# A change to a kernel

A Trainium2 kernel in raw Bass. Each change is traced through the code before it is run; then its result is given, and at the end why.

## The inputs

From the reference program:

~~~python
kernel_name = 'mk_adj_ffn_d2_adj_r2_2003b8'
~~~

The reference program's inputs, by name, type and shape:

~~~text
x: float32 [4096, 128]
adj: float32 [4096, 4096]
L0_gnn_gat_W: float32 [3, 128, 128]
L0_gnn_gat_a: float32 [3, 256, 1]
L0_gnn_edge_Wih: float32 [384, 128]
L0_gnn_edge_Whh: float32 [384, 128]
L0_gnn_edge_bih: float32 [384]
L0_gnn_edge_bhh: float32 [384]
L0_gnn_node_Wih: float32 [384, 128]
L0_gnn_node_Whh: float32 [384, 128]
L0_gnn_node_bih: float32 [384]
L0_gnn_node_bhh: float32 [384]
L0_ffn_Wr: float32 [128, 8]
L0_ffn_W1s: float32 [128, 512]
L0_ffn_b1s: float32 [512]
L0_ffn_W2s: float32 [512, 128]
L0_ffn_b2s: float32 [128]
L0_ffn_W1p: float32 [8, 128, 512]
L0_ffn_b1p: float32 [8, 512]
L0_ffn_W2p: float32 [8, 512, 128]
L0_ffn_b2p: float32 [8, 128]
L1_gnn_W1: float32 [128, 16]
L1_gnn_W2: float32 [16, 128, 128]
L1_gnn_b: float32 [16, 128]
L1_ffn_Wg: float32 [128, 8]
L1_ffn_bg: float32 [8]
L1_ffn_bias: float32 [8]
L1_ffn_W1: float32 [8, 128, 256]
L1_ffn_b1: float32 [8, 256]
L1_ffn_W2: float32 [8, 256, 128]
L1_ffn_b2: float32 [8, 128]
~~~

## The kernel

This version passes the check below. Parts that the changes do not touch are left out, as marked.

~~~python
import math
from contextlib import ExitStack
import concourse.bass as bass
from concourse import mybir
F32, BF16, FP16 = mybir.dt.float32, mybir.dt.bfloat16, mybir.dt.float16
I32, I16, F8 = mybir.dt.int32, mybir.dt.int16, mybir.dt.float8e4
BYTES = {F32: 4, BF16: 2, FP16: 2, I32: 4, I16: 2, F8: 1}
ALU = mybir.AluOpType
ACT = mybir.ActivationFunctionType
AX = mybir.AxisListType.X
ROP = bass.bass_isa.ReduceOp
ds = bass.ds
P = 128
N = 4096
NT = N // P
CH = 512
NC = N // CH
# ... lines 18 to 21 left out
CW = 1024
NW = N // CW
TS = 4
AS = 4
# ... lines 26 to 28 left out
QT = 8
LEVEL = 64
KL = 21
STEP = 55.5
SHIFT = 713.0 / 64.0
PART = KL * HEADS
# ... lines 35 to 41 left out
EPS = 1e-5
SLOPE = 0.2
K1 = 16
NE = 8
FFN0 = (9, 4)
FFN1 = (8, 2)
C_ID, C_OFF, C_ONE, C_SD, C_SC, C_KK, C_PR, C_SG, C_AV, C_ST, C_END = (
# ... lines 49 to 51 left out
def build(nc, a, out):
    with ExitStack() as ctx:
        base = (nc.sbuf_base + 63) // 64 * 64
        KB = 1024
        small = [base]
        R = base + 6 * KB
        def sb(name, shape, dt, kb=None):
            size = BYTES[dt] * math.prod(shape[1:])
            if kb is None:
                off = small[0]
                small[0] = (off + size + 63) // 64 * 64
                assert small[0] <= R
            else:
                off = R + int(kb * KB)
            return nc.alloc_sbuf_tensor_at(name, shape, dt, offset=off)
# ... lines 67 to 78 left out
        ident, offd = cst[:, C_ID:C_ID + P], cst[:, C_OFF:C_OFF + P]
# ... lines 80 to 83 left out
        mean = cst[:, C_AV:C_AV + P]
# ... lines 85 to 91 left out
        stat = sb("stat", [P, 6, NT], F32)
        zero = sb("zero", [P, CH], BF16)
        xT = sb("xT", [P, N], F32, 0)
# ... lines 95 to 102 stand in the diff
        uvr = sb("uvr", [P, NT, 6], F32, 59)
        keep = sb("keep", [P, NT * N], F8, 0)
        Ar = [sb(f"Ar{i}", [P, N], F32, 128 + 16 * i) for i in range(MS)]
# ... lines 106 to 141 left out
        KR = sb("KR", [P, HEADS, N], I16, 100)
        RD = sb("RD", [P, HEADS, RB], F32, 124)
        esP = sb("esP", [P, HEADS, N], F32, 136)
        esT = esP[:, 0, :]
# ... lines 146 to 151 stand in the diff
        gZ = [sb(f"gZ{i}", [P, CH], F32, 44 + 2 * i) for i in range(2)]
        gM = [sb(f"gM{i}", [P, CH], F32, 48 + 2 * i) for i in range(2)]
        gU = [sb(f"gU{i}", [P, CH], F32, 52 + 2 * i) for i in range(2)]
        Wr = sb("Wr", [P, NE], F32, 62.25)
# ... lines 156 to 162 left out
        fWs = [sb(f"fWs{i}", [P, 18 * KB // 4], F32, 64 + 18 * i) for i in range(2)]
        fB1 = sb("fB1", [P, 36], F32, 100)
        fB2 = sb("fB2", [P, 9], F32, 100.5)
        hTp = [sb(f"hTp{i}", [P, N], BF16, 101 + 8 * i) for i in range(2)]
# ... lines 167 to 169 left out
        fW = [[sb(f"fW{i}{j}", [P, 18 * KB // 4], BF16, 162 + 18 * i + 9 * j) for j in range(2)]
              for i in range(2)]
        hidp = [sb(f"hidp{i}", [P, 2, CW], BF16, 64 + 4 * i) for i in range(9)]
        bw2f = sb("bw2f", [P, K1 * P], F32, 64)
        bw2 = [sb(f"bw2{i}", [P, K1 * P], BF16, 72 + 4 * i) for i in range(2)]
        bw1 = sb("bw1", [P, K1], F32, 80)
        bw1b = [sb(f"bw1b{i}", [P, K1], BF16, 80.25 + .25 * i) for i in range(2)]
# ... lines 177 to 179 left out
        h3b = [sb(f"h3b{i}", [P, N], BF16, 84 + 8 * i) for i in range(2)]
        prod = [sb(f"prod{i}", [P, P, K1], F32, 100 + 8 * i) for i in range(2)]
        nodek = sb("nodek", [P, NT, K1], F32, 116)
# ... lines 183 to 188 left out
        psum = ctx.enter_context(nc.psum_tensor("psum", [P, NC, CH], F32))
        flat = psum[:, :, :].rearrange("p b c -> p (b c)")
# ... lines 191 to 197 left out
        def S(*names):
            return [sem(n) for n in names]
        cst_in, x_in, gat_in, spilled = S("cst_in", "x_in", "gat_in", "spilled")
# ... lines 201 to 207 stand in the diff
        neg_rows, neg_tot, nsign_ok, x_sum, x_in2, x_mask, x_diag = S(
            "neg_rows", "neg_tot", "nsign_ok", "x_sum", "x_in2", "x_mask", "x_diag")
        range_l, range_g, groups_ok, frac_ok, wm_ok = S(
# ... lines 211 to 224 left out
        gbr_ok, g_in, g_ps, g_gate, g_nin, g_tanh, g_new, g_scaled, g_used, dve_upd, seen = S(
            "gbr_ok", "g_in", "g_ps", "g_gate", "g_nin", "g_tanh", "g_new", "g_scaled", "g_used", "dve_upd", "seen")
        r_in, r_ps, r_sel, r_exp, r_tr, r_mk8, r_out = S(
            "r_in", "r_ps", "r_sel", "r_exp", "r_tr", "r_mk8", "r_out")
        up_done, act_done, down_done, y_used = [S(f"{n}_0", f"{n}_1") for n in
# ... lines 230 to 236 stand in the diff
            "b_x_hi", "b_x")
        l_in = S("l_in0", "l_in1", "l_in2", "l_in3")
        l_hi, l_lo, l_mm, l_add = S("l_hi", "l_lo", "l_mm", "l_add")
# ... lines 240 to 245 stand in the diff
        block = ctx.enter_context(nc.Block())
        @block.sync
        def _(sp):
            sp.dma_start(cst[:, :], a["consts"]).then_inc(cst_in, 16)
            sp.dma_start(xT[:, :], a["xT"]).then_inc(x_in, 16)
# ... lines 251 to 254 left out
            for n in range(MS, NT):
                if n == NT // 2:
                    sp.wait_ge(ln_done, 2)
                    sp.dma_start(hT_d, hT[:, :]).then_inc(spilled, 16)
# ... lines 259 to 283 left out
            sp.dma_start(hT[:, :], hT_d).then_inc(th_in, 16)
# ... lines 285 to 298 left out
            for s in range(TS):
                sp.wait_ge(t_out[s], nsign * (16 * NT // TS) + 16)
# ... lines 301 to 306 stand in the diff
            with sp.Fori(0, NRB) as rb:
                with sp.Fori(0, nsign) as sg:
# ... lines 309 to 326 left out
            def ffn_loads(k, nE, nF):
                if k == 1:
                    sp.wait_ge(l_mm, NT + 4)
                for name, tile in (("Wr", Wr[:, :]), ("rb", rb2[:, :, :]),
                                   ("W1", fWs[0][:, 0:nE * nF * P]), ("W2", fWs[1][:, 0:nE * nF * P]),
                                   ("B1", fB1[:, 0:nE * nF]), ("B2", fB2[:, 0:nE])):
# ... lines 333 to 340 left out
                def weights(q, e):
                    sp.dma_start(mB[e][:, :], mk_d[k][e, ds(q * CW, CW)].partition_broadcast(P)).then_inc(mB_in[e // 2], 16)
# ... lines 343 to 373 left out
        def _(pool):
# ... lines 375 to 396 left out
            for rb in range(NRB):
                with pool.Fori(0, nsign) as sg:
                    for lo, hi in ((0, rb * TPB), (rb * TPB, rb * TPB + TPB), (rb * TPB + TPB, NT)):
                        if lo == hi:
                            continue
                        with pool.Fori(lo // AS, hi // AS) as i:
                            for s in range(AS):
# ... lines 404 to 408 left out
                                else:
                                    pool.sem_inc(a_prep, 1)
                                pool.wait_ge(a_hi, n + 1)
                if rb > 0:
                    head_sums(rb - 1)
# ... lines 414 to 434 stand in the diff
                pool.wait_ge(b_prod_d, n + 3)
                pool.wait_ge(b_sum, n + 1)
                pool.tensor_tensor(halves[s][:, :, :], prod[s][:, :, 0:K1 // 2], prod[s][:, :, K1 // 2:],
                                   ALU.add).then_inc(b_half, 1)
            def split_x(n, s):
                hi = Xb[0][:, ds(n, 1), :].rearrange("p o f -> p (o f)")
                pool.wait_ge(b_x_hi, n + 1)
                pool.tensor_tensor(Xb[1][:, ds(n, 1), :].rearrange("p o f -> p (o f)"), xf[s][:, :], hi,
                                   ALU.subtract).then_inc(b_x, 1)
            pool.sem_inc(b_half, 2)
            pool.sem_inc(b_x, 2)
# ... lines 446 to 453 left out
        def ln_scalar(act):
# ... lines 455 to 463 left out
            def deviation(hf):
                act.wait_ge(ln_var, hf + 1)
                nc.scalar.activation(stat[:, 3, 16 * hf:16 * hf + 16], stat[:, 2, 16 * hf:16 * hf + 16],
                                     ACT.Sqrt).then_inc(ln_std, 1)
            def turned_back(hf):
                act.wait_ge(ln_back, hf + 1)
                nc.scalar.activation(hT[:, hf * N // 2:(hf + 1) * N // 2], flat[:, hf * N // 2:(hf + 1) * N // 2],
                                     ACT.Copy).then_inc(ln_done, 1)
# ... lines 472 to 479 left out
            negative(3)
            negative(4)
# ... lines 482 to 497 stand in the diff
            act.wait_ge(nsign_ok, 1)
            nsign = act.value_load(nsg[0:1, 0:1], min_val=1, max_val=2)
# ... lines 500 to 561 left out
            def gates(n, s):
                act.wait_ge(g_ps, n + 1)
                act.wait_ge(g_new, n + 1)
# ... lines 565 to 568 left out
            def candidate(n, s):
                act.wait_ge(g_nin, n + 3)
# ... lines 571 to 575 left out
                    candidate(2 * q + s, s)
# ... lines 577 to 592 stand in the diff
                    act.wait_ge(act_done[k], q * (nE * nF) + 2 + j + 1)
                    act.wait_ge(down_done[k], q * nE + (j - ring) // nF + hold + 1)
                    nc.scalar.activation(hidp[j % ring][:, 0, :], hid[j % HB][:, :],
                                         ACT.Copy).then_inc(hid_hi[k], 1)
                def hidden(q, j):
                    act.wait_ge(hid_lo[k], q * (nE * nF) + j + 1)
                    act.wait_ge(up_done[k], q * (nE * nF) + j + 1)
                    nc.scalar.activation(hid[j % HB][:, :], flat[:, j % 2 * CW:j % 2 * CW + CW], func,
                                         bias=fB1[:, j:j + 1]).then_inc(act_done[k], 1)
                    if j % 2:
                        high(q, j - 1)
                        if k == 1:
                            high(q, j)
                for j in range(HB):
                    hidden(0, j)
                act.wait_ge(r_sel, 3 * k + 2)
                nc.scalar.activation(rs[:, 3, :], rs[:, 2, :], ACT.Exp).then_inc(r_exp, 1)
                for b in range(4):
                    act.wait_ge(r_tr, 4 * k + b + 1)
                    half = N // 2 + b % 2 * (N // 4)
                    nc.scalar.activation(mk8[:, b * N // 4:(b + 1) * N // 4], flat[0:NE, half:half + N // 4],
                                         ACT.Copy).then_inc(r_mk8, 1)
                with act.Fori(0, NW - 1) as q:
                    for j in range(HB, nE * nF):
                        hidden(q, j)
                    for j in range(HB):
# ... lines 619 to 635 stand in the diff
                act.wait_ge(b_ps, n + 1)
                act.wait_ge(b_half, n + 1)
                for k in range(K1 // 2):
# ... lines 639 to 642 left out
            def high_x(n, s):
                act.wait_ge(b_sum, n + 3)
                nc.scalar.activation(Xb[0][:, ds(n, 1), :].rearrange("p o f -> p (o f)"), xf[s][:, :],
                                     ACT.Copy).then_inc(b_x_hi, 1)
# ... lines 647 to 655 left out
            with act.Fori(0, NT // 4) as i:
                for s in range(4):
# ... lines 658 to 664 stand in the diff
                for t in range(16 * hf, 16 * hf + 16):
                    last = nc.tensor.transpose(flat[:, t * P:(t + 1) * P], xT[:, t * P:(t + 1) * P], ident)
                last.then_inc(ln_turned, 1)
            for hf in range(2):
                pe.wait_ge(ln_normed, hf + 1)
# ... lines 670 to 697 stand in the diff
            pe.wait_ge(x_in, 16)
            ln_tensor(pe)
            pe.wait_ge(gat_in, 32)
            pe.wait_ge(ln_done, 2)
# ... lines 702 to 712 left out
            for b in range(2):
                nc.tensor.matmul(psum[:, b, 0:288], zero[:, 0:P], zero[:, 0:288], start=True, stop=False,
                                 skip_group_check=True)
# ... lines 716 to 737 left out
            def levels(mask, w, done):
                for q in range(NC):
                    last = nc.tensor.matmul(psum[:, q, :], w,
                                            mask(q * CH, CH), start=False, stop=False,
                                            skip_group_check=True)
                last.then_inc(done, 1)
            with pe.Fori(0, groups) as g:
                pe.wait_ge(lv_ind, 24 * g + 1)
                for q in range(NC):
                    nc.tensor.matmul(psum[:, q, :], zero[:, 0:P], zero[:, :], start=True, stop=False,
                                     skip_group_check=True)
                for t in range(NT):
                    if t % QT == 0:
                        pe.wait_ge(lv_w, 4 * g + t // QT + 1)
                        nc.tensor.matmul(psum[:, 0, 0:1], zero[:, 0:P], zero[:, 0:1], start=False, stop=False,
                                         skip_group_check=True)
# ... lines 754 to 758 left out
                nc.tensor.matmul(psum[:, 0, 0:1], zero[:, 0:P], zero[:, 0:1], start=False, stop=False,
                                 skip_group_check=True).then_inc(lv_all, 1)
# ... lines 761 to 781 left out
            def attend(rb, m, s):
# ... lines 783 to 787 left out
                for h in (HEADS, 0, 1, 2):
# ... lines 789 to 796 left out
                    hi = Ahi[s % AS][:, :] if h == HEADS else ph[s % 2][:, h, :]
                    lo = Alo[s % AS][:, :] if h == HEADS else pl[s % 2][:, h, :]
# ... lines 799 to 804 left out
            for rb in range(NRB):
                for s in range(AU):
                    attend(rb, 0, s)
# ... lines 808 to 814 stand in the diff
                for s in range(2):
                    src = (nsT, esT)[s][:, nlast(q)]
                    hh = hT[:, nlast(q)]
                    pe.wait_ge(g_nin, 2 * q + s + 1)
# ... lines 819 to 824 left out
                                         start=False, stop=True)
# ... lines 826 to 842 stand in the diff
                        j = e * nF + f
                        pe.wait_ge(act_done[k], q * (nE * nF) + j + 1)
                        for w, (x, y) in enumerate(parts):
# ... lines 846 to 850 left out
                def down(q, e):
                    pe.wait_ge(y_used[k], q * nE + e + (2 if nE % 2 and e == 0 else 1))
                    for f in range(nF):
                        j = e * nF + f
                        pe.wait_ge(hid_lo[k], q * (nE * nF) + HB + j + 1)
                        for w, (x, y) in enumerate(parts):
                            for b in range(2):
                                last = nc.tensor.matmul(psum[:, 4 + e % 2 * 2 + b, :],
                                                        fW[1][x][:, j * P:(j + 1) * P],
                                                        hidp[j % ring][:, y, b * CH:b * CH + CH],
                                                        start=(f == 0 and w == 0), stop=(f == nF - 1 and w == 2))
                    last.then_inc(down_done[k], 1)
                pe.wait_ge(r_sel, 3 * k + 1)
# ... lines 864 to 869 stand in the diff
                    last = nc.tensor.transpose(flat[0:NE, N // 2 + t % 16 * P:N // 2 + t % 16 * P + P],
                                               s1[:, t, :], ident)
# ... lines 872 to 874 left out
                with pe.Fori(0, NW - 1) as q:
                    for e in range(nE):
                        up(q + (e + lag) // nE, (e + lag) % nE)
                        down(q, e)
                for e in range(nE):
# ... lines 880 to 900 stand in the diff
                    n = 2 * i + s
# ... lines 902 to 911 left out
            pe.wait_ge(b_in, 64)
            nc.tensor.matmul(psum[:, 0, 0:P], bw1T[:, :], bb[:, :], start=True, stop=True).then_inc(b_node, 1)
            pe.wait_ge(b_node_ok, 2)
            for q in range(NC):
                nc.tensor.matmul(psum[:, q, :], wb[:, :], hT[:, q * CH:(q + 1) * CH], start=True, stop=False,
                                 skip_group_check=True)
            pe.wait_ge(b_x, NT + 2)
            pe.sem_inc(l_mm, 4)
            with pe.Fori(0, NT // 4) as i:
                for s in range(4):
# ... lines 922 to 924 left out
                    for w, mv in ((0, A4hi), (0, A4lo), (1, A4hi)):
                        for q in range(NC):
                            last = nc.tensor.matmul(psum[:, q, :], Xb[w][:, ds(n, 1), :].rearrange("p o f -> p (o f)"),
# ... lines 928 to 934 stand in the diff
            V = nc.vector
            c = Chain(dve, dve_steps)
            def inverse_root(t):
                c.link(V.reciprocal(stat[:, 4, t], stat[:, 3, t]))
                c.link(V.tensor_tensor(stat[:, 5, t], stat[:, 4, t], stat[:, 4, t], ALU.mult))
                c.link(V.tensor_tensor(stat[:, 5, t], stat[:, 5, t], stat[:, 2, t], ALU.mult))
                c.link(V.tensor_scalar(stat[:, 5, t], stat[:, 5, t], -0.5, 1.5, ALU.mult, ALU.add))
                return V.tensor_tensor(stat[:, 4, t], stat[:, 4, t], stat[:, 5, t], ALU.mult)
# ... lines 943 to 950 left out
            def ln_vector():
                def centred(hf):
                    t = slice(16 * hf, 16 * hf + 16)
                    ps = flat[:, hf * N // 2:(hf + 1) * N // 2].rearrange("p (t f) -> p t f", f=P)
                    dve.wait_ge(ln_turned, hf + 1)
                    c.link(V.tensor_reduce(stat[:, 0, t], ps, AX, ALU.add))
                    c.link(V.tensor_scalar(stat[:, 1, t], stat[:, 0, t], 1.0 / P, None, ALU.mult))
                    V.tensor_tensor(hn[:, t, :], ps, stat[:, 1, t].unsqueeze(2).to_broadcast([P, 16, P]),
                                    ALU.subtract).then_inc(ln_centred, 1)
                def variance(hf):
                    t = slice(16 * hf, 16 * hf + 16)
                    dve.wait_ge(ln_squared, hf + 1)
                    c.link(V.tensor_reduce(stat[:, 0, t], sq[:, :, :], AX, ALU.add))
                    V.tensor_scalar(stat[:, 2, t], stat[:, 0, t], 1.0 / P, EPS, ALU.mult, ALU.add).then_inc(ln_var, 1)
                def normed(hf):
                    t = slice(16 * hf, 16 * hf + 16)
                    dve.wait_ge(ln_std, hf + 1)
                    dve.wait_ge(ln_var, hf + 1)
                    dve.wait_ge(ln_centred, hf + 1)
                    c.link(inverse_root(t))
                    V.tensor_tensor(hn[:, t, :], hn[:, t, :], stat[:, 4, t].unsqueeze(2).to_broadcast([P, 16, P]),
                                    ALU.mult).then_inc(ln_normed, 1)
# ... lines 973 to 979 left out
                variance(1)
# ... lines 981 to 1005 stand in the diff
            ln_vector()
# ... lines 1007 to 1013 left out
            ps = psum[:, 1, 0:6 * NT].rearrange("p (t x) -> p t x", x=6)
# ... lines 1015 to 1090 left out
            def level_weights(l, sg, g, cap, exp, last):
                rows = QT * HEADS
# ... lines 1093 to 1100 left out
                def weighted(k):
                    th = slice(sg * NT * HEADS + k * rows, sg * NT * HEADS + (k + 1) * rows)
                    high = lw[:, QT * k:QT * k + QT, 0:PART]
# ... lines 1104 to 1119 left out
            with dve.Fori(0, groups) as g:
# ... lines 1121 to 1149 left out
                def gathered(q):
                    c_q = slice(q * CH, (q + 1) * CH)
# ... lines 1152 to 1163 left out
            with dve.Fori(0, nsign) as sg:
                def scaled(t, s):
                    dve.wait_ge(t_ps, sg * NT + t + 1)
                    dve.wait_ge(t_lo, sg * NT + t + 1)
                    V.scalar_tensor_tensor(
                        out=tf[s][:, :, :], in0=psum[:, s, :].rearrange("p (h f) -> p h f", f=P),
                        scalar=sgn[:, ds(sg, 1)],
                        in1=wm4[:, ds(sg * NT + t, 1), :].rearrange("p o h -> p (o h)").unsqueeze(2)
                        .to_broadcast([P, HEADS + 1, P]),
                        op0=ALU.mult, op1=ALU.mult).then_inc(t_mul, 1)
                def low(t, s):
                    dve.wait_ge(t_hi, sg * NT + t + 1)
                    V.tensor_tensor(tb[s][:, :, 1, :], tf[s][:, :, :], tb[s][:, :, 0, :],
                                    ALU.subtract).then_inc(t_lo, 1)
# ... lines 1178 to 1194 left out
            def weighted_parts(rb, m, s):
# ... lines 1196 to 1204 left out
                V.tensor_tensor(pl[s % 2][:, :, :], ss[s % 2][:, :, :],
                                Alo[s % AS][:, :].unsqueeze(1).to_broadcast([P, HEADS, RB]), ALU.mult).then_inc(a_pl, 1)
# ... lines 1207 to 1215 left out
            for rb in range(NRB):
# ... lines 1217 to 1219 left out
                        evacuate(rb - 1)
                with dve.Fori(1, nsign * (NT // AU)) as m:
# ... lines 1222 to 1228 stand in the diff
            dve.sem_inc(g_nin, 2)
            dve.sem_inc(g_new, 2)
            def reset(q, s, n):
                gc = Chain(dve, dve_gru, n)
                dve.wait_ge(g_new, n + 1)
# ... lines 1234 to 1237 left out
                V.tensor_tensor(gM[s][:, :], gM[s][:, :], psum[:, 4 * s + 2, :], ALU.add).then_inc(g_nin, 1)
            def update(q, s, n):
                gc = Chain(dve, dve_upd, 2 * n)
                dve.wait_ge(g_tanh, n + 1)
                dve.wait_ge(g_used, n + 1)
                gc.link(V.tensor_tensor(gU[s][:, :], hT[:, nlast(q)], gM[s][:, :], ALU.subtract))
                gc.link(V.tensor_tensor(gU[s][:, :], gU[s][:, :], gZ[s][:, :], ALU.mult))
                V.tensor_tensor(gU[s][:, :], gU[s][:, :], gM[s][:, :], ALU.add).then_inc(g_new, 1)
# ... lines 1246 to 1253 left out
            def ffn_vector(k, nE, nF):
                fsem, per = (dve_ffn0, dve_ffn1)[k], 2 * NE + (nE - NE)
                credits, hold, ring, lag = 2, (3, 4)[k], (9, 8)[k], (1, 2)[k]
# ... lines 1257 to 1268 stand in the diff
                for r, sel in enumerate((s1, s2)):
                    c.link(V.tensor_reduce(rs[:, r, :], lg[:, :, :], AX, ALU.max))
                    c.link(V.tensor_tensor(rq[:, :, :], lg[:, :, :], rs[:, r, :].unsqueeze(2).to_broadcast(T),
# ... lines 1272 to 1279 left out
                V.tensor_tensor(rs[:, 2, :], rs[:, 1, :], rs[:, 0, :], ALU.subtract).then_inc(r_sel, 1)
                dve.wait_ge(r_exp, k + 1)
                c.link(V.tensor_scalar(rs[:, 5, :], rs[:, 3, :], 1.0, None, ALU.add))
                c.link(V.reciprocal(rs[:, 6, :], rs[:, 5, :]))
                c.link(V.tensor_tensor(rs[:, 7, :], rs[:, 6, :], rs[:, 3, :], ALU.mult))
# ... lines 1285 to 1290 stand in the diff
                        dve.wait_ge(down_done[k], q * nE + (j - ring) // nF + hold + 1)
                        V.tensor_copy(hidp[j % ring][:, 0, :], hid[j % HB][:, :]).then_inc(hid_hd, 1)
                    def lo(j):
                        if k == 1:
                            dve.wait_ge(hid_hi[k], q * (nE * nF) + j + 1)
                        elif j % 2:
                            dve.wait_ge(hid_hd, q * (nE * nF // 2) + j // 2 + 1)
                        else:
                            dve.wait_ge(hid_hi[k], q * (nE * nF // 2) + j // 2 + 1)
                        V.tensor_tensor(hidp[j % ring][:, 1, :], hid[j % HB][:, :], hidp[j % ring][:, 0, :],
                                        ALU.subtract).then_inc(hid_lo[k], 1)
                    for j in range(e * nF, (e + 1) * nF, 2):
                        if k == 0:
                            hi(j + 1)
                        lo(j)
                        lo(j + 1)
                def weighted(q, e, f):
                    xq, p = xT[:, wide(q)], e - (nE - NE)
# ... lines 1309 to 1319 left out
                    dve.sem_inc(y_used[k], 1)
# ... lines 1321 to 1327 left out
                for e in range(lag):
                    high(0, e)
# ... lines 1330 to 1344 stand in the diff
            def products(n, s):
                dve.wait_ge(b_ps, n + 1)
                dve.wait_ge(b_half, n + 1)
                V.tensor_tensor(prod[s][:, :, K1 // 2:].rearrange("p f k -> p k f"),
                                psum[:, 4 * s + 2:4 * s + 4, :].rearrange("p b (k f) -> p (b k) f", f=P),
                                nodek[:, ds(n, 1), K1 // 2:].rearrange("p o k -> p (o k)").unsqueeze(2)
                                .to_broadcast([P, K1 // 2, P]), ALU.mult).then_inc(b_prod_d, 1)
# ... lines 1352 to 1363 left out
            dve.wait_ge(b_node, 2)
            V.tensor_copy(wb[:, :], psum[:, 0, 0:P]).then_inc(b_node_ok, 1)
            with dve.Fori(0, NT // 4) as i:
                for s in range(4):
                    dve.wait_ge(l_hi, 4 * i + s + 1)
                    dve.wait_ge(l_mm, 4 * i + s + 1)
                    V.tensor_tensor(A4lo[s][:, :], A4[s][:, :], A4hi[s][:, :], ALU.subtract).then_inc(l_lo, 1)
            dve.wait_ge(l_mm, NT + 4)
            for q in range(NC):
                xq = xT[:, q * CH:(q + 1) * CH]
# ... lines 1374 to 1380 stand in the diff
    import concourse.bacc as bacc
    from concourse import mybir as mb
    from concourse.bass_utils import run_bass_kernel_spmd as run
    g = {k: np.asarray(v) for k, v in inputs.items()}
# ... lines 1385 to 1395 left out
    for h in range(HEADS):
        for part in range(2):
            rows = slice(part * PART + h * KL, part * PART + (h + 1) * KL)
# ... lines 1399 to 1403 left out
    consts[:, C_KK:C_KK + KL] = np.arange(KL)
    consts[:, C_PR:C_PR + NE] = NE - np.arange(NE)
    consts[:, C_SG], consts[:, C_SG + 1] = 1, -1
# ... lines 1407 to 1412 stand in the diff
        "gatWT": g[p0 + "gat_W"].transpose(2, 0, 1).reshape(P, -1),
        "gatA": g[p0 + "gat_a"].reshape(HEADS, 2, P).transpose(2, 0, 1),
        "gruW": np.stack([g[p0 + n].T for n in ("edge_Wih", "edge_Whh", "node_Wih", "node_Whh")], 1),
        "gruB": np.stack([tiles_last(g[p0 + n], 3) for n in ("edge_bih", "edge_bhh", "node_bih", "node_bhh")], 1),
# ... lines 1417 to 1443 left out
~~~

## The check

Each version is built for the chip and then run in the instruction-level simulator with its race detector on. The run must end, and the outputs must be finite and agree with the reference within bounds. A version can fail by a data race, a semaphore race, a deadlock, NaN or inf, wrong values, a read of memory that it has not written, or a refusal by the build. The simulator fills memory that was never written with NaN and refuses most reads of bytes that still belong to an earlier tile.

## Change 1, to the kernel above

~~~diff
--- before.py
+++ after.py
@@ -95,8 +95,7 @@
         hT = sb("hT", [P, N], F32, 16)
         hn = sb("hn", [P, NT, P], F32, 32)
         sq = sb("sq", [P, NT // 2, P], F32, 48)
-        hc = sb("hc", [P, N], F32, 32)
-        sqT = [sb(f"sqT{i}", [P, CH], F32, kb) for i, kb in enumerate((48, 50, 120, 122))]
+        sqT = [sb(f"sqT{i}", [P, CH], F32, kb) for i, kb in enumerate((32, 34, 36, 38))]
         gwTt = sb("gwTt", [P, HEADS * P], F32, 56)
         ga = sb("ga", [P, HEADS, 2], F32, 58)
         wa = sb("wa", [P, 2, HEADS], F32, 58.25)
@@ -146,6 +145,7 @@
         nsT = sb("nsT", [P, N], F32, 184)
         dB = sb("dB", [P, N], F32, 104)
         gruW = sb("gruW", [P, 4, 3 * P], F32, 56)
+        centre = sb("centre", [P, P], F32, 200.75)
         gruB = sb("gruB", [P, 4, 3], F32, 62)
         gbr = sb("gbr", [P, 2, 2], F32, 62.125)
         gR = [sb(f"gR{i}", [P, CH], F32, 40 + 2 * i) for i in range(2)]
@@ -201,7 +201,7 @@
         dve_steps, dve_lv, dve_ffn0, dve_gru, dve_ffn1 = S("dve_steps", "dve_lv", "dve_ffn0", "dve_gru", "dve_ffn1")
         ln_turned, ln_centred, ln_squared, ln_var, ln_std, ln_normed, ln_back, ln_done = S(
             "ln_turned", "ln_centred", "ln_squared", "ln_var", "ln_std", "ln_normed", "ln_back", "ln_done")
-        lt_mean, lt_centred, lt_squared, lt_sum = S("lt_mean", "lt_centred", "lt_squared", "lt_sum")
+        lt_centred, lt_squared, lt_copied, lt_sum = S("lt_centred", "lt_squared", "lt_copied", "lt_sum")
         uv_ps, uv_ok = S("uv_ps", "uv_ok")
         m_in = S("m_in0", "m_in1", "m_in2", "m_in3")
         m_diag, m_mask, m_neg, m_sum = S("m_diag", "m_mask", "m_neg", "m_sum")
@@ -230,7 +230,7 @@
                                                 ("up_done", "act_done", "down_done", "y_used")]
         hid_hi, hid_lo = [S(f"{n}_0", f"{n}_1") for n in ("hid_hi", "hid_lo")]
         hid_hd, = S("hid_hd")
-        fw_hi, fh_hi, f_lo = S("fw_hi", "fh_hi", "f_lo")
+        fw_hi, fw_lo, fh_hi, f_lo = S("fw_hi", "fw_lo", "fh_hi", "f_lo")
         mB_in = S("mB_in0", "mB_in1", "mB_in2", "mB_in3")
         b_in, b_hi, b_split, b_w_lo, b_ps, b_node, b_node_ok, b_prod_a, b_prod_d, b_half, b_sum, b_x_hi, b_x = S(
             "b_in", "b_hi", "b_split", "b_w_lo", "b_ps", "b_node", "b_node_ok", "b_prod_a", "b_prod_d", "b_half", "b_sum",
@@ -240,6 +240,7 @@
         out_done, = S("out_done")
         def nlast(q):
             return ds(q * CH, CH)
+        LNB = 3
         turn = [(t + NT // 2) % NT for t in range(NT)]
         def wide(q):
             return ds(q * CW, CW)
@@ -301,6 +302,7 @@
                 sp.sem_inc(seen, 1)
             sp.dma_start(gruW[:, :, :], a["gruW"]).then_inc(g_in, 16)
             sp.dma_start(gruB[:, :, :], a["gruB"]).then_inc(g_in, 16)
+            sp.dma_start(centre[:, :], a["centre"]).then_inc(g_in, 16)
             sp.wait_ge(rden_ok, 1)
             sp.dma_start(rden_d.rearrange("i (a b) -> (i a) b", b=P), den96[:, :]).then_inc(rden_out, 16)
             sp.wait_ge(rden_out, 16)
@@ -414,21 +416,33 @@
             head_sums(NRB - 1)
             pool.wait_ge(x_in, 64)
             pool.sem_inc(g_used, 2)
-            with pool.Fori(0, NC) as q:
-                for s in range(2):
-                    n = 2 * q + s
-                    pool.wait_ge(g_new, n + 3)
-                    pool.sem_inc(seen, 1)
-                    pool.tensor_tensor(gU[s][:, :], gU[s][:, :], dB[:, nlast(q)], ALU.mult).then_inc(g_scaled, 1)
-                    pool.wait_ge(g_scaled, n + 1)
-                    pool.wait_ge(g_used, n + 2)
-                    pool.sem_inc(seen, 1)
-                    pool.tensor_tensor(xT[:, nlast(q)], xT[:, nlast(q)], gU[s][:, :], ALU.add).then_inc(g_used, 1)
+            def weighted_in(lo, hi):
+                with pool.Fori(lo, hi) as q:
+                    for s in range(2):
+                        n = 2 * q + s
+                        pool.wait_ge(g_new, n + 3)
+                        pool.sem_inc(seen, 1)
+                        pool.tensor_tensor(gU[s][:, :], gU[s][:, :], dB[:, nlast(q)], ALU.mult).then_inc(g_scaled, 1)
+                        pool.wait_ge(g_scaled, n + 1)
+                        pool.wait_ge(g_used, n + 2)
+                        pool.sem_inc(seen, 1)
+                        pool.tensor_tensor(xT[:, nlast(q)], xT[:, nlast(q)], gU[s][:, :], ALU.add).then_inc(g_used, 1)
+            half = FFN0[0] * FFN0[1] * P // 2
+            weighted_in(0, 3)
+            pool.wait_ge(r_in, 96)
+            pool.tensor_copy(fW[0][0][:, 0:2 * half], fWs[0][:, 0:2 * half]).then_inc(fw_hi, 1)
+            weighted_in(3, 5)
+            pool.wait_ge(fw_hi, 1)
+            pool.tensor_tensor(fW[0][1][:, 0:half], fWs[0][:, 0:half], fW[0][0][:, 0:half], ALU.subtract).then_inc(fw_lo, 1)
+            weighted_in(5, 7)
+            pool.tensor_tensor(fW[0][1][:, half:2 * half], fWs[0][:, half:2 * half], fW[0][0][:, half:2 * half],
+                               ALU.subtract).then_inc(fw_lo, 1)
+            weighted_in(7, NC)
             def bilinear_weights():
                 pool.wait_ge(b_hi, 1)
+                pool.tensor_tensor(bw1b[1][:, :], bw1[:, :], bw1b[0][:, :], ALU.subtract).then_inc(b_w_lo, 1)
+                pool.wait_ge(b_hi, 5)
                 pool.tensor_tensor(bw2[1][:, :], bw2f[:, :], bw2[0][:, :], ALU.subtract).then_inc(b_w_lo, 1)
-                pool.wait_ge(b_hi, 2)
-                pool.tensor_tensor(bw1b[1][:, :], bw1[:, :], bw1b[0][:, :], ALU.subtract).then_inc(b_w_lo, 1)
             bilinear_weights()
             def halve(n, s):
                 pool.wait_ge(b_prod_a, n + 3)
@@ -482,16 +496,24 @@
             turned_back(1)
             for n in range(5, NT):
                 negative(n)
-        def lt_scalar(act, k, between=lambda: None):
-            for q in range(NC):
+        def lt_scalar(act, k, high):
+            def squared(q):
                 act.wait_ge(lt_centred, NC * k + q + 1)
                 if q >= 4:
                     act.wait_ge(lt_sum, NC * k + q - 3)
-                nc.scalar.activation(sqT[q % 4][:, :], hc[:, q * CH:(q + 1) * CH],
-                                     ACT.Square).then_inc(lt_squared, 1)
-            between()
-            act.wait_ge(ln_var, 3 + k)
-            nc.scalar.activation(stat[:, 3, :], stat[:, 2, :], ACT.Sqrt).then_inc(ln_std, 1)
+                nc.scalar.activation(sqT[q % 4][:, :], psum[:, q % LNB, :], ACT.Square).then_inc(lt_squared, 1)
+                nc.scalar.activation(hT[:, q * CH:(q + 1) * CH], psum[:, q % LNB, :], ACT.Copy).then_inc(lt_copied, 1)
+            for b in range(NC // 2):
+                squared(2 * b)
+                squared(2 * b + 1)
+                act.wait_ge(ln_var, 3 + 4 * k + b)
+                nc.scalar.activation(stat[:, 3, 8 * b:8 * b + 8], stat[:, 2, 8 * b:8 * b + 8],
+                                     ACT.Sqrt).then_inc(ln_std, 1)
+                if b:
+                    high(2 * b - 2)
+                    high(2 * b - 1)
+            high(NC - 2)
+            high(NC - 1)
         @block.scalar
         def _(act):
             ln_scalar(act)
@@ -577,16 +599,22 @@
             gates(2 * NC - 1, 1)
             candidate(2 * NC - 2, 0)
             candidate(2 * NC - 1, 1)
-            def ffn_weights(k, nE, nF):
-                act.wait_ge(r_in, 96 * (k + 1))
-                for i in range(2):
-                    nc.scalar.activation(fW[i][0][:, 0:nE * nF * P], fWs[i][:, 0:nE * nF * P],
+            def ffn_rows(k, nE, nF):
+                half = nE * nF * P // 2
+                def weights(i, p):
+                    act.wait_ge(r_in, 96 * (k + 1))
+                    nc.scalar.activation(fW[i][0][:, p * half:(p + 1) * half], fWs[i][:, p * half:(p + 1) * half],
                                          ACT.Copy).then_inc(fw_hi, 1)
-            def ffn_scalar(k, nE, nF, func):
-                for q in range(NC):
+                def high(q):
                     act.wait_ge(ln_done, 3 + NC * 2 * k + q)
                     nc.scalar.activation(hTp[0][:, q * CH:(q + 1) * CH], hT[:, q * CH:(q + 1) * CH],
                                          ACT.Copy).then_inc(fh_hi, 1)
+                    if k == 1 and q in (2, 3):
+                        weights(0, q - 2)
+                    if q in (4, 5):
+                        weights(1, q - 4)
+                return high
+            def ffn_scalar(k, nE, nF, func):
                 act.sem_inc(act_done[k], 2)
                 ring, hold = (9, 8)[k], (3, 4)[k]
                 def high(q, j):
@@ -619,17 +647,18 @@
                         hidden(q + 1, j)
                 for j in range(HB, nE * nF):
                     hidden(NW - 1, j)
-            ffn_weights(0, *FFN0)
-            lt_scalar(act, 0)
+            lt_scalar(act, 0, ffn_rows(0, *FFN0))
             ffn_scalar(0, *FFN0, ACT.Gelu)
-            lt_scalar(act, 1)
-            act.wait_ge(b_in, 64)
-            nc.scalar.activation(bw2[0][:, :], bw2f[:, :], ACT.Copy).then_inc(b_hi, 1)
-            nc.scalar.activation(bw1b[0][:, :], bw1[:, :], ACT.Copy).then_inc(b_hi, 1)
-            for q in range(NC):
+            def bilinear_rows(q):
+                if q == 0:
+                    act.wait_ge(b_in, 64)
+                    nc.scalar.activation(bw1b[0][:, :], bw1[:, :], ACT.Copy).then_inc(b_hi, 1)
                 act.wait_ge(ln_done, 3 + NC + q)
                 nc.scalar.activation(h3b[0][:, q * CH:(q + 1) * CH], hT[:, q * CH:(q + 1) * CH],
                                      ACT.Copy).then_inc(b_hi, 1)
+                if q == 2:
+                    nc.scalar.activation(bw2[0][:, :], bw2f[:, :], ACT.Copy).then_inc(b_hi, 1)
+            lt_scalar(act, 1, bilinear_rows)
             act.wait_ge(b_node_ok, 1)
             act.sem_inc(b_prod_a, 2)
             def scaled_products(n, s):
@@ -658,7 +687,7 @@
                     act.wait_ge(l_in[s], i * 16 + 16)
                     act.wait_ge(l_mm, 4 * i + s + 1)
                     nc.scalar.activation(A4hi[s][:, :], A4[s][:, :], ACT.Copy).then_inc(l_hi, 1)
-            lt_scalar(act, 2, lambda: ffn_weights(1, *FFN1))
+            lt_scalar(act, 2, ffn_rows(1, *FFN1))
             ffn_scalar(1, *FFN1, ACT.Relu)
         def ln_tensor(pe):
             for hf in range(2):
@@ -670,28 +699,47 @@
                 for t in range(16 * hf, 16 * hf + 16):
                     last = nc.tensor.transpose(flat[:, t * P:(t + 1) * P], hn[:, t, :], ident)
                 last.then_inc(ln_back, 1)
-        def lt_tensor(pe, k):
-            for q in range(NC):
-                if k == 0:
-                    pe.wait_ge(g_nin, 2 * NC + (1 if q < 4 else 2))
-                    pe.wait_ge(g_used, 2 * q + 4)
-                if k == 2:
-                    pe.wait_ge(l_add, q + 1)
-                nc.tensor.matmul(psum[:, q, :], mean, xT[:, q * CH:(q + 1) * CH], start=True,
-                                 stop=True).then_inc(lt_mean, 1)
-            for q in range(NC):
+        def lt_tensor(pe, k, ready, banks, rows):
+            def centred(q):
+                ready(q)
+                if q >= LNB:
+                    pe.wait_ge(lt_copied, NC * k + q - LNB + 1)
+                nc.tensor.matmul(psum[:, q % LNB, :], centre[:, :], xT[:, q * CH:(q + 1) * CH], start=True,
+                                 stop=True).then_inc(lt_centred, 1)
+            def variance(q):
                 pe.wait_ge(lt_squared, NC * k + q + 1)
+                if q == 0:
+                    banks()
+                if q % 2 == 0 and q:
+                    pe.wait_ge(ln_var, 2 + 4 * k + q // 2)
                 for t in range(4):
-                    last = nc.tensor.matmul(psum[:, 0, 4 * q + t:4 * q + t + 1], sqT[q % 4][:, t * P:(t + 1) * P],
+                    last = nc.tensor.matmul(psum[:, 7, 4 * q + t:4 * q + t + 1], sqT[q % 4][:, t * P:(t + 1) * P],
                                             mean[:, 0:1], start=(q == 0 and t == 0), stop=True,
                                             skip_group_check=True)
                 last.then_inc(lt_sum, 1)
-            pe.wait_ge(ln_normed, 3 + k)
-            for t in range(NT):
-                last = nc.tensor.transpose(flat[:, t * P:(t + 1) * P], stat[:, 4, t:t + 1].to_broadcast([P, P]),
-                                           ident)
-                if t % 4 == 3:
-                    last.then_inc(ln_back, 1)
+            def spread(q):
+                pe.wait_ge(ln_normed, 3 + 4 * k + q // 2)
+                if q >= LNB:
+                    pe.wait_ge(ln_done, 2 + NC * k + q - LNB + 1)
+                for t in range(4 * q, 4 * q + 4):
+                    last = nc.tensor.transpose(psum[:, 4 + q % LNB, t % 4 * P:t % 4 * P + P],
+                                               stat[:, 4, t:t + 1].to_broadcast([P, P]), ident)
+                last.then_inc(ln_back, 1)
+            centred(0)
+            centred(1)
+            for b in range(NC // 2):
+                variance(2 * b)
+                variance(2 * b + 1)
+                if 2 * b + 2 < NC:
+                    centred(2 * b + 2)
+                    centred(2 * b + 3)
+                if b:
+                    rows(2 * b - 2)
+                    rows(2 * b - 1)
+                spread(2 * b)
+                spread(2 * b + 1)
+            rows(NC - 2)
+            rows(NC - 1)
         @block.tensor
         def _(pe):
             pe.wait_ge(cst_in, 16)
@@ -808,7 +856,7 @@
                 with pe.Fori(1, nsign * (NT // AU)) as m:
                     for s in range(AU):
                         attend(rb, m, s)
-            pe.wait_ge(g_in, 32)
+            pe.wait_ge(g_in, 48)
             pe.wait_ge(ns_out, 2 * NRB)
             pe.wait_ge(es_out, HEADS * NRB)
             with pe.Fori(0, NC) as q:
@@ -826,17 +874,23 @@
                     nc.tensor.matmul(psum[:, 4 * s + 2, :], gruW[:, 2 * s, 2 * P:], src, start=True, stop=True)
                     nc.tensor.matmul(psum[:, 4 * s + 3, :], gruW[:, 2 * s + 1, 2 * P:], hh, start=True,
                                      stop=True).then_inc(g_ps, 1)
+            def routed(k):
+                def rows(q):
+                    if q == 0:
+                        pe.wait_ge(r_in, 96 * (k + 1))
+                    pe.wait_ge(ln_done, 3 + NC * 2 * k + q)
+                    for t in range(4 * q, 4 * q + 4):
+                        last = nc.tensor.matmul(psum[:, 3, NE * t:NE * t + NE], hT[:, t * P:(t + 1) * P], Wr[:, :],
+                                                start=(t == 0), stop=True, skip_group_check=True)
+                    if q == NC - 1:
+                        last.then_inc(r_ps, 1)
+                return rows
             def ffn_tensor(k, nE, nF):
                 ring, hold, lag = (9, 8)[k], (3, 4)[k], (1, 2)[k]
-                pe.wait_ge(r_in, 96 * (k + 1))
-                for t in range(NT):
-                    if t % 4 == 0:
-                        pe.wait_ge(ln_done, 3 + NC * 2 * k + t // 4)
-                    last = nc.tensor.matmul(psum[:, 0, NE * t:NE * t + NE], hT[:, t * P:(t + 1) * P], Wr[:, :],
-                                            start=(t == 0), stop=True, skip_group_check=True)
-                last.then_inc(r_ps, 1)
                 pe.sem_inc(down_done[k], hold)
-                pe.wait_ge(f_lo, (NC + 2) * (k + 1))
+                pe.wait_ge(f_lo, (NC + 1) * k + NC + k)
+                if k == 0:
+                    pe.wait_ge(fw_lo, 2)
                 parts = ((0, 0), (0, 1), (1, 0))
                 def up(q, e):
                     for f in range(nF):
@@ -864,6 +918,7 @@
                 for e in range(lag):
                     up(0, e)
                 pe.wait_ge(r_sel, 3 * k + 3)
+                pe.wait_ge(f_lo, (NC + 1) * k + NC + k + 1)
                 for t in range(NT):
                     if t in (16, 24):
                         pe.wait_ge(r_mk8, 4 * k + t // 8 - 1)
@@ -880,21 +935,29 @@
                     if e + lag < nE:
                         up(NW - 1, e + lag)
                     down(NW - 1, e)
-            lt_tensor(pe, 0)
+            def updated(q):
+                if q == 0:
+                    pe.wait_ge(g_nin, 2 * NC + 1)
+                pe.wait_ge(g_used, 2 * q + 4)
+            lt_tensor(pe, 0, updated, lambda: pe.wait_ge(g_nin, 2 * NC + 2), routed(0))
             ffn_tensor(0, *FFN0)
-            pe.wait_ge(y_used[0], NW * FFN0[0] + 2)
-            pe.wait_ge(dve_ffn0, NW * (2 * NE + 1))
-            lt_tensor(pe, 1)
+            def weighed(q):
+                if q == 0:
+                    pe.wait_ge(y_used[0], NW * FFN0[0] + 2)
+                    pe.wait_ge(dve_ffn0, NW * (2 * NE + 1))
+            def nodes(q):
+                if q == 0:
+                    pe.wait_ge(b_w_lo, 1)
+                pe.wait_ge(b_split, q + 1)
+                for t in range(4 * q, 4 * q + 4):
+                    for w, (x, y) in enumerate(((0, 0), (0, 1), (1, 0))):
+                        last = nc.tensor.matmul(psum[:, 3, K1 * t:K1 * t + K1], h3b[x][:, t * P:(t + 1) * P],
+                                                bw1b[y][:, :], start=(t == 0 and w == 0), stop=True,
+                                                skip_group_check=True)
+                if q == NC - 1:
+                    last.then_inc(b_node, 1)
+            lt_tensor(pe, 1, weighed, lambda: None, nodes)
             pe.wait_ge(b_w_lo, 2)
-            for t in range(NT):
-                if t % 4 == 0:
-                    pe.wait_ge(b_split, t // 4 + 1)
-                    pe.wait_ge(ln_done, 2 + 2 * NC)
-                for w, (x, y) in enumerate(((0, 0), (0, 1), (1, 0))):
-                    last = nc.tensor.matmul(psum[:, 0, K1 * t:K1 * t + K1], h3b[x][:, t * P:(t + 1) * P],
-                                            bw1b[y][:, :], start=(t == 0 and w == 0), stop=True,
-                                            skip_group_check=True)
-            last.then_inc(b_node, 1)
             pe.wait_ge(b_node_ok, 1)
             with pe.Fori(0, NT // 2) as i:
                 for s in range(2):
@@ -928,7 +991,7 @@
                                                     mv[s][:, q * CH:(q + 1) * CH], start=False, stop=False,
                                                     skip_group_check=True)
                     last.then_inc(l_mm, 1)
-            lt_tensor(pe, 2)
+            lt_tensor(pe, 2, lambda q: pe.wait_ge(l_add, q + 1), lambda: pe.wait_ge(l_add, 7), routed(1))
             ffn_tensor(1, *FFN1)
         @block.vector
         def _(dve):
@@ -981,25 +1044,29 @@
                 mask(3)
                 normed(1)
                 mask(4)
-            def low_weights(k, nE, nF):
-                for i in range(2):
-                    dve.wait_ge(fw_hi, 2 * k + i + 1)
-                    V.tensor_tensor(fW[i][1][:, 0:nE * nF * P], fWs[i][:, 0:nE * nF * P],
-                                    fW[i][0][:, 0:nE * nF * P], ALU.subtract).then_inc(f_lo, 1)
-            def lt_vector(k, between=lambda: None):
-                for q in range(NC):
-                    xq = slice(q * CH, (q + 1) * CH)
-                    dve.wait_ge(lt_mean, NC * k + q + 1)
-                    V.tensor_tensor(hc[:, xq], xT[:, xq], psum[:, q, :], ALU.subtract).then_inc(lt_centred, 1)
-                between()
-                dve.wait_ge(lt_sum, NC * (k + 1))
-                V.tensor_scalar(stat[:, 2, :], psum[:, 0, 0:NT], EPS, None, ALU.add).then_inc(ln_var, 1)
-                dve.wait_ge(ln_std, 3 + k)
-                inverse_root(slice(0, NT)).then_inc(ln_normed, 1)
-                for q in range(NC):
-                    xq = slice(q * CH, (q + 1) * CH)
+            def low_weights(k, nE, nF, i):
+                dve.wait_ge(fw_hi, 3 + 2 * (k + i - (k == 0)))
+                V.tensor_tensor(fW[i][1][:, 0:nE * nF * P], fWs[i][:, 0:nE * nF * P],
+                                fW[i][0][:, 0:nE * nF * P], ALU.subtract).then_inc(f_lo, 1)
+            def lt_vector(k, low):
+                def scaled(q):
                     dve.wait_ge(ln_back, 3 + NC * k + q)
-                    V.tensor_tensor(hT[:, xq], hc[:, xq], psum[:, q, :], ALU.mult).then_inc(ln_done, 1)
+                    dve.wait_ge(lt_copied, NC * k + q + 1)
+                    V.tensor_tensor(hT[:, q * CH:(q + 1) * CH], hT[:, q * CH:(q + 1) * CH], psum[:, 4 + q % LNB, :],
+                                    ALU.mult).then_inc(ln_done, 1)
+                for b in range(NC // 2):
+                    dve.wait_ge(lt_sum, NC * k + 2 * b + 2)
+                    V.tensor_scalar(stat[:, 2, 8 * b:8 * b + 8], psum[:, 7, 8 * b:8 * b + 8], EPS, None,
+                                    ALU.add).then_inc(ln_var, 1)
+                    if b:
+                        low(2 * b - 2)
+                        low(2 * b - 1)
+                    dve.wait_ge(ln_std, 3 + 4 * k + b)
+                    inverse_root(slice(8 * b, 8 * b + 8)).then_inc(ln_normed, 1)
+                    scaled(2 * b)
+                    scaled(2 * b + 1)
+                low(NC - 2)
+                low(NC - 1)
             dve.wait_ge(cst_in, 16)
             c.link(V.memset(zero[:, :], 0.0))
             c.link(V.tensor_copy(selC[:, :], selCf))
@@ -1222,7 +1289,7 @@
                     for s in range(AU):
                         weighted_parts(rb, m, s)
             evacuate(NRB - 1)
-            dve.wait_ge(g_in, 32)
+            dve.wait_ge(g_in, 48)
             for s in range(2):
                 V.tensor_tensor(gbr[:, s, :], gruB[:, 2 * s, 0:2], gruB[:, 2 * s + 1, 0:2],
                                 ALU.add).then_inc(gbr_ok, 1)
@@ -1257,12 +1324,8 @@
                 T = [P, NT, NE]
                 dve.sem_inc(y_used[k], credits)
                 dve.sem_inc(hid_lo[k], HB)
-                for q in range(NC):
-                    c_q = slice(q * CH, (q + 1) * CH)
-                    dve.wait_ge(fh_hi, NC * k + q + 1)
-                    V.tensor_tensor(hTp[1][:, c_q], hT[:, c_q], hTp[0][:, c_q], ALU.subtract).then_inc(f_lo, 1)
                 dve.wait_ge(r_ps, k + 1)
-                ps = psum[:, 0, 0:NT * NE].rearrange("p (t e) -> p t e", e=NE)
+                ps = psum[:, 3, 0:NT * NE].rearrange("p (t e) -> p t e", e=NE)
                 V.tensor_tensor(lg[:, :, :], ps, rb2[:, 0, :].unsqueeze(1).to_broadcast(T), ALU.add).then_inc(r_sel, 1)
                 dve.wait_ge(r_sel, 3 * k + 1)
                 c.link(V.tensor_tensor(lg[:, :, :], lg[:, :, :], rb2[:, 1, :].unsqueeze(1).to_broadcast(T), ALU.add))
@@ -1285,6 +1348,7 @@
                 c.link(V.tensor_tensor(s1[:, :, :], s1[:, :, :], rs[:, 6, :].unsqueeze(2).to_broadcast(T), ALU.mult))
                 c.link(V.tensor_tensor(s2[:, :, :], s2[:, :, :], rs[:, 7, :].unsqueeze(2).to_broadcast(T), ALU.mult))
                 V.tensor_tensor(s1[:, :, :], s1[:, :, :], s2[:, :, :], ALU.add).then_inc(r_sel, 1)
+                low_weights(k, nE, nF, 1)
                 def high(q, e):
                     def hi(j):
                         dve.wait_ge(act_done[k], q * (nE * nF) + 2 + j + 1)
@@ -1330,15 +1394,23 @@
                 with dve.Fori(0, NW - 1) as q:
                     chunk(q, True)
                 chunk(NW - 1, False)
-            lt_vector(0, lambda: low_weights(0, *FFN0))
+            def ffn_low(k, weights=lambda: None):
+                def low(q):
+                    c_q = slice(q * CH, (q + 1) * CH)
+                    dve.wait_ge(fh_hi, NC * k + q + 1)
+                    V.tensor_tensor(hTp[1][:, c_q], hT[:, c_q], hTp[0][:, c_q], ALU.subtract).then_inc(f_lo, 1)
+                    if q == 4:
+                        weights()
+                return low
+            def bilinear_low(q):
+                c_q = slice(q * CH, (q + 1) * CH)
+                dve.wait_ge(b_hi, q + 2 + (q > 2))
+                V.tensor_tensor(h3b[1][:, c_q], hT[:, c_q], h3b[0][:, c_q], ALU.subtract).then_inc(b_split, 1)
+            lt_vector(0, ffn_low(0))
             ffn_vector(0, *FFN0)
-            lt_vector(1)
-            for q in range(NC):
-                c_q = slice(q * CH, (q + 1) * CH)
-                dve.wait_ge(b_hi, q + 3)
-                V.tensor_tensor(h3b[1][:, c_q], hT[:, c_q], h3b[0][:, c_q], ALU.subtract).then_inc(b_split, 1)
+            lt_vector(1, bilinear_low)
             dve.wait_ge(b_node, 1)
-            V.tensor_copy(nodek[:, :, :], psum[:, 0, :].rearrange("p (t k) -> p t k", k=K1)).then_inc(b_node_ok, 1)
+            V.tensor_copy(nodek[:, :, :], psum[:, 3, :].rearrange("p (t k) -> p t k", k=K1)).then_inc(b_node_ok, 1)
             dve.wait_ge(b_node_ok, 1)
             dve.sem_inc(b_prod_d, 2)
             dve.sem_inc(b_sum, 2)
@@ -1374,7 +1446,7 @@
                 V.scalar_tensor_tensor(out=xq, in0=psum[:, q, :], scalar=0.0, in1=xq, op0=ALU.max,
                                        op1=ALU.add).then_inc(l_add, 1)
             dve.wait_ge(l_add, NC)
-            lt_vector(2, lambda: low_weights(1, *FFN1))
+            lt_vector(2, ffn_low(1, lambda: low_weights(1, *FFN1, 0)))
             ffn_vector(1, *FFN1)
 def kernel(**inputs):
     import numpy as np
@@ -1407,6 +1479,7 @@
     p0, p1, q0, q1 = "L0_gnn_", "L0_ffn_", "L1_gnn_", "L1_ffn_"
     arrays = {
         "consts": consts,
+        "centre": (np.eye(P) - 1 / P).astype(np.float32),
         "xT": g["x"].T,
         "adjT": g["adj"].T,
         "gatW": g[p0 + "gat_W"].transpose(1, 0, 2).reshape(P, -1),
~~~

### Trace

1. Hunks in order:
- `hc` goes and `sqT` moves to 32..40 KB. `centre` (512 B at 200.75) is added, with its DMA counted in `g_in` (48).
- `lt_mean` goes; `lt_copied` and `fw_lo` come; `LNB = 3`.
- The pool loop is split, with the first FFN weight's high and low parts between the pieces. The bilinear split is reordered.
- `lt_scalar`, `lt_tensor` and `lt_vector` become a pipeline: centring in banks 0-2, routing or node sums in bank 3, scale in banks 4-6, variance in bank 7.
- The FFN weight and row splits move into callbacks, with new counts on `fw_hi`, `f_lo`, `b_hi`, `ln_var` and `ln_done`.
- The final `lt_tensor(pe, 2, ...)` gets `ready` = `l_add` q+1 and `banks` = `l_add` 7.

2. `centre` ends at 201.25 KB past R, and R is base + 6 KB, so it ends about 207.25 KB past base. The Trainium skill's SBUF page gives about 208 KB usable. In bytes: 201.25·1024 + 6144 = 212224 past base, against 208·1024 = 212992, leaving 768 bytes for the base offset under that figure. The base is not printed, and `Ar` already reaches high offsets, depending on the hidden `MS`. No fault can be shown. The host supplies `eye - 1/P`, which is symmetric, so `centre.T @ xT` subtracts the feature mean. `pe.wait_ge(g_in, 48)` covers the load.

3. Does the pipeline lock up? PE: centred 0 and 1, variance 0 and 1, centred 2 and 3. ACT: squared 0 and 1, then waits `ln_var` 3+4k, which DVE gives after `lt_sum` 8k+2. centred(3) wants `lt_copied` 8k+1, given by ACT's first copy. spread(0) wants `ln_normed` 3+4k, which follows the square root. At b=1, variance(2) wants `ln_var` 3+4k, already given; DVE posts b=1's variance and then waits in low(0) for `fh_hi`. ACT runs high(0) after its b=1 square root, and that needs only the posted variance. PE's rows(0) wants `ln_done` 3+8k, from scaled(0). At b=3, spread(7) wants `ln_done` 8k+7, from scaled(4), already issued in DVE's b=2. No cycle appears.

4. Is bank reuse in the pipeline ordered? centred(q) waits for the copy of chunk q-3, and ACT's square of that chunk precedes the copy in its FIFO. spread(q) waits `ln_done` 2+8k+q-2, which is chunk q-3's multiply. Bank 7 is written for the next pair only after `ln_var` shows the previous pair's read. squared(4) overwrites `sqT[0]` after `lt_sum` 8k+1. All are closed by printed waits.

5. Does the first pass (k=0) collide with the GRU? `g_nin` starts at 2; 17 means n=14 (s=0, banks 0-3) is finished, and 18 means n=15 (banks 4-7). centred uses banks 0-2 after 17; variance(0) calls `banks` with `g_nin` 18 before bank 7. These match.

6. `hTp` at 101..117 overlaps `dB` at 104..120, which the pool still reads. ACT's high(3) writes 104..105, `dB` chunk 0, after squared(5), hence `g_used` 14: chunks 0-5 consumed. DVE's low(0) writes 109..110, inside `dB` chunk 2, after `fh_hi` 1, hence squared(3) and `g_used` 10: chunks 0-3 consumed. low(3) writes 112..113, chunk 4, with chunks 0-5 consumed. high(4) onward follow squared(7), with `g_used` 18. The overlap is ordered.

7. Could ACT's `fw_hi` increments meet the pool's wait for 1? They follow squared(7), so `g_used` 18, which lies after that pool wait. Totals: 1 from pool, 3 after ACT's k=0 halves, 5 and 7 in k=1; `low_weights` asks 3, 5, 7. `fW[0][*]` covers 162..180, over heads 1 and 2 of `esP`; GRU reads `esT` (136..152) and `nsT` (184..200). The pool's own `head_sums` precede it. The conditions under which `r_in` reaches 96 stand in omitted lines and are not guessed.

8. `f_lo`: k=0 rows give 8 and weight 1 gives 9; PE asks 8, then 9. For k=1, rows and weight 0 give 18, then 19; PE asks 18, then 19. `b_hi`: bw1b 1, chunks 0-2 give 2-4, bw2 5, chunk 3 gives 6. DVE asks q+2+(q>2), so 2, 3, 4, 6; pool asks 1 and 5. Correct.

9. Pass k=1: `weighed` waits for `y_used` and `dve_ffn0` before bank 0, so the FFN's down banks 4-7 have been consumed. Bank 3's node sums are copied before `b_node_ok` lets the bilinear matmuls begin.

10. Pass k=2: the last linear stage fills all eight banks. DVE reads them in order with `in0=psum[:, q, :]`, each `.then_inc(l_add, 1)`. So q=0 gives 1, q=6 gives 7, and q=7, which reads bank 7, gives 8. DVE's own `dve.wait_ge(l_add, NC)` with NC = 8 confirms the count. centred(0) waits 1 for bank 0, and centred(1) waits 2 for bank 1. Then variance(0) waits `lt_squared` 17 and `pe.wait_ge(l_add, 7)`, and its matmuls write `psum[:, 7, 0:1]` to `psum[:, 7, 3:4]`. At `l_add` = 7 only banks 0 to 6 have been read.

11. Does another wait cover bank 7? `lt_squared` 17 depends only on ACT's square of bank 0, hence on `l_add` 1. centred(7)'s `l_add` 8 comes later in PE's program. DVE's `lt_sum` wait orders DVE's later variance read, not this write. Nothing orders the q=7 read of 512 columns before PE's write. At the moment 7 is reached, DVE is just beginning q=7, so the overlap is likely in time too. The Trainium skill's PSUM page says TensorE writing and VectorE reading one bank and quadrant together is a collision; it also asks for guarding by bank. The overlap here is even in the same columns 0-3, whose overwritten data would spoil `xT` chunk 7.

12. Banks 3 to 6 are properly covered by 7, since rows and spread come after variance(0). Only bank 7 is short, by one count.

13. Weighed: the counts and overlaps in passes 0 and 1 close, and no lock-up shows. The remaining fault is the unordered DVE read of bank 7 against PE's variance matmul in the third normalisation, which the race detector should report as a data race before any output comparison.

Verdict before the run: it fails with a data race (chance of passing: 6 in 100).

### Result

The version failed with a data race.

~~~text
PsumBankConflict: PSUM bank conflict (core 0): PE WRITE(psum) and the earlier DVE READ(psum) both use PSUM bank 7, partitions 0-31, and nothing orders them: the earlier instruction is DVE instruction #1231 and engine PE is only synchronized with DVE instructions through #1230.
Prior Instruction I-14554 : DVE TensorScalarPtr out=[dt.float32@xT_58_set+3584:[[4096, 128], [1, 512]]] in=[dt.float32@psum_set+3584:[[4096, 128], [1, 512]], 0, dt.float32@xT_58_set+3584:[[4096, 128], [1, 512]]] op0=AluOpType.max reverse0=False op1=AluOpType.add reverse1=False apply_transpose=False is_tensor_scalar_addr=False is_scalar_tensor_tensor=True is_tensor_tensor_scan=False negate_second_output=False  update:S[l_add]++1
Current Instruction I-11234 :  PE Matmult wait:S[l_add]>=7 out=[dt.float32@psum_set+3584:[[4096, 128], [1, 1]]] in=[dt.float32@cst_49_set+427:[[619, 128], [1, 1]], dt.float32@sqT0_62_set:[[512, 128], [1, 128]]] start_tensor_calc=True stop_tensor_calc=True tile_size=(128, 128) tile_position=(0, 0) 
~~~

## Trying a fix

Steps 10 and 11 found this. Instruction I-14554 is the q=7 `scalar_tensor_tensor`, DVE #1231; I-11234 is the first bank 7 variance matmul, whose `S[l_add]>=7` synchronizes PE only through #1230. The `banks` wait of `lt_tensor(pe, 2, ...)` must ask for 8.

~~~diff
--- before.py
+++ after.py
@@ -992,5 +992,5 @@
                                                     skip_group_check=True)
                     last.then_inc(l_mm, 1)
-            lt_tensor(pe, 2, lambda q: pe.wait_ge(l_add, q + 1), lambda: pe.wait_ge(l_add, 7), routed(1))
+            lt_tensor(pe, 2, lambda q: pe.wait_ge(l_add, q + 1), lambda: pe.wait_ge(l_add, NC), routed(1))
             ffn_tensor(1, *FFN1)
         @block.vector
~~~

With NC = 8 the wait covers the read of bank 7, and with it every bank. DVE issues all eight `l_add` increments before it enters `lt_vector(2, ...)`, and they need nothing from the third normalisation on PE, so no deadlock arises. The later `ready` waits ask for at most 8. The remaining risk is a second fault in the later FFN pass or in omitted lines, such as the `r_in` loads, that the race hid. Chance of passing: 88 in 100.

The patched version passed the check.

The run confirms that waiting for 8 removes the reported conflict, and no further fault shows; the patched version was not run on a chip. The patch cures the fault. It gives up only the overlap of `variance(0)`, and of what follows it on PE, with the `q` = 7 read; `centred(0)` and `centred(1)` keep their early start. Asking for `NC` in `ready` at q = 0 would also order it, but would hold back those two as well.

## Why change 1 failed

The deciding rule is the one on the Trainium skill's PSUM page: accesses by two engines to one bank and quadrant must be ordered. Before the change, the third normalisation first wrote bank 7 in its mean matmul of `q` = 7, behind `pe.wait_ge(l_add, q + 1)`, and its variance sums went to bank 0. By that page a chip can be harmed too: a collision error and wrong read data. No chip run shows it.

The trace in hindsight. Steps 10 and 11 decided it, and they hold. Two details of step 3 are false for the second normalisation. There `rows(0)` is `nodes(0)`, which waits for `b_w_lo` 1 and `b_split` 1 and not for `ln_done` 3+8k, and `low(0)` is `bilinear_low(0)`, which waits for `b_hi` 2 and not for `fh_hi`. Those waits lead back to `bilinear_rows(0)` on ACT and `scaled(0)` on DVE, so the finding of no cycle stands. The patched version's pass, with one count altered, supports the simulator side of steps 3 to 9: no lock-up, and no reported race over `hTp` and `dB`. It also shows that `centre`, left open in step 2 because the base is not printed, fits. Step 7 left the conditions for `r_in` reaching 96 to omitted lines; the pass reports no fault there.

To carry over. When a change moves a PSUM result to another bank, recount the wait before its first write against the last reader of that bank: with one increment per bank in order, bank b is free at b + 1, not at b.
